# A change to a kernel

A Trainium2 kernel in raw Bass. Each change is traced through the code before it is run; then its result is given, and at the end why.

## The inputs

From the reference program:

~~~python
kernel_name = 'mk_vit_tower_d1_tok_img768_r4_ecd18a'
~~~

The reference program's inputs, by name, type and shape:

~~~text
x: float32 [2, 32, 128, 128]
L0_tok_conv_w: float32 [128, 32, 8, 8]
L0_tok_conv_b: float32 [128]
L0_tok_ln1_g: float32 [2, 128]
L0_tok_ln1_b: float32 [2, 128]
L0_tok_qkv_w: float32 [2, 128, 1536]
L0_tok_out_w: float32 [2, 512, 128]
L0_tok_out_b: float32 [2, 128]
L0_tok_ln2_g: float32 [2, 128]
L0_tok_ln2_b: float32 [2, 128]
L0_tok_ff1_w: float32 [2, 128, 512]
L0_tok_ff1_b: float32 [2, 512]
L0_tok_ff2_w: float32 [2, 512, 128]
L0_tok_ff2_b: float32 [2, 128]
L0_tok_lnf_g: float32 [128]
L0_tok_lnf_b: float32 [128]
L0_tok_head_w: float32 [128, 192]
L0_tok_head_b: float32 [192]
L0_attn_W_qkv: float32 [192, 576]
L0_attn_W_out: float32 [192, 192]
L0_attn_b_out: float32 [192]
L0_ffn_w_fc: float32 [768, 192]
L0_ffn_b_fc: float32 [768]
L0_ffn_w_proj: float32 [192, 768]
L0_ffn_b_proj: float32 [192]
L0_ffn_alpha_e: float32 [3]
L0_ffn_alpha_r: float32 [3]
~~~

## The kernel

This version passes the check below. Parts that the changes do not touch are left out, as marked.

~~~python
from contextlib import ExitStack
import numpy as np
import concourse.bass as bass
from concourse import mybir
F32 = mybir.dt.float32
F32R = mybir.dt.float32r
ALU = mybir.AluOpType
ACT = mybir.ActivationFunctionType
AX_X = mybir.AxisListType.X
P = 128
IMAGES, LAYERS = 2, 2
CHANNELS, SIDE, PATCH = 32, 128, 8
TOKENS = (SIDE // PATCH) ** 2
TILES = TOKENS // P
D = 128
KCONV = CHANNELS * PATCH * PATCH // P
HEADS, DH = 8, 64
INNER = HEADS * DH
PAIRS = INNER // P
FF = 512
FC = FF // P
E = 192
EC = 96
ECH = E // EC
H3, D3 = 12, 16
HMAX = 768
HC = HMAX // P
# ... lines 28 to 30 left out
HSEG, ESEG = HMAX // SEG, E // SEG
EPS_LN, EPS_Z = 1e-5, 1e-6
STEPS = IMAGES * LAYERS
COL = {}
# ... lines 35 to 44 left out
def build(nc, small, embed0, patches1, qkv_w, rest_w, rows, mix, fc_w, proj_w, head_w, aqkv_w, aout_w, out):
    with ExitStack() as ctx:
        def sb(name, shape, dt=F32):
            return ctx.enter_context(nc.sbuf_tensor(name, shape, dt))
        def sem(name):
            return ctx.enter_context(nc.semaphore(name))
        def sems(name):
            return [sem(f"{name}{i}") for i in range(IMAGES)]
# ... lines 53 to 57 left out
        ident = small_sb[:, 0:P]
        headmask = small_sb[0:EC, P:P + EC]
        def col(name, n=0, parts=P):
            at = P + EC + COL[name][0] + n
            return small_sb[0:parts, at:at + 1]
# ... lines 63 to 71 left out
        qkvw_parts = [parts(f"qkvw{l}", [P, 3 * INNER]) for l in range(LAYERS)]
        ff1w_parts = [parts(f"ff1w{l}", [P, FF]) for l in range(LAYERS)]
        aqkvw_parts = parts("aqkvw", [EC, ECH, 3 * E])
# ... lines 75 to 99 left out
        def ff2w(l, c):
            at = PAIRS * D + FF + c * D
# ... lines 102 to 106 left out
        hb = per_image("hb", [P, TILES, E])
# ... lines 108 to 111 left out
        xn = per_image("xn", [P, TILES, E])
        yT = per_image("yT", [P, TOKENS])
        yT_hi, yT_lo = (list(z) for z in zip(*(parts(f"yT{i}", [P, TOKENS]) for i in range(IMAGES))))
        yT3_hi, yT3_lo = (list(z) for z in zip(*(parts(f"yT3_{i}", [EC, ECH, TOKENS]) for i in range(IMAGES))))
        nkmax = per_image("nkmax", [P, PAIRS])
        kexp = shared("kexp", [P, PAIRS, TOKENS])
        ksum = per_image("ksum", [P, PAIRS])
        rksum = per_image("rksum", [P, PAIRS])
        ktok = shared("ktok", [P, TILES, INNER])
        vtok = shared("vtok", [P, TILES, INNER])
        nqmax = per_image("nqmax", [P, TILES, HEADS])
        q = shared("q", [P, TILES, INNER])
        qsum = per_image("qsum", [P, TILES, HEADS])
        rqsum = per_image("rqsum", [P, TILES, HEADS])
        qn = shared("qn", [P, TILES, INNER])
        qT = shared("qT", [P, TILES, INNER])
        ctxbd = shared("ctxbd", [P, PAIRS, P])
        cw = shared("cw", [P, PAIRS, D])
        hid = shared("hid", [P, FC, TOKENS])
# ... lines 131 to 136 left out
        hid3 = [patches1_sb[:, HC * i:HC * (i + 1), :] for i in range(IMAGES)]
        kv3 = per_image("kv3", [EC, ECH, EC])
# ... lines 139 to 141 left out
        qzT3 = per_image("qzT3", [EC, ECH, TOKENS])
        cw3 = per_image("cw3", [EC, ECH, E])
        outs = per_image("outs", [P, TILES, E])
# ... lines 145 to 150 stand in the diff
            + [f"qkv{l}" for l in range(LAYERS)] + [f"rest{l}" for l in range(LAYERS)])}
        consts_set = sem("consts_set")
        zeroed = sem("zeroed")
        alpha_ready = sem("alpha_ready")
        mix_psum = sem("mix_psum")
        mix_copied = sem("mix_copied")
        split_hi, split_lo = ({n: sem(f"{n}_{part}") for n in ("qkv0", "qkv1", "ff1_0", "ff1_1", "aqkv", "fc")}
                              for part in ("hi", "lo"))
        fc_mixed = sem("fc_mixed")
        mixed_weights = sem("mixed_weights")
        conv_done, embT_ready, emb_turned, x_ready = (sems(n) for n in ("conv_done", "embT_ready", "emb_turned", "x_ready"))
        stats_done, mv_done, var_ready, rstd_ready, xn_ready, turned, yT_ready, yT_hi_ready, yT_lo_ready = (
            sems(n) for n in ("stats_done", "mv_done", "var_ready", "rstd_ready", "xn_ready", "turned", "yT_ready",
                              "yT_hi_ready", "yT_lo_ready"))
# ... lines 165 to 170 stand in the diff
        q_turned, qT_ready, ctx_done, ctxbd_ready, cw_done, rksum_ready, cw_ready, att_done = (
            sems(n) for n in ("q_turned", "qT_ready", "ctx_done", "ctxbd_ready", "cw_done", "rksum_ready",
                              "cw_ready", "att_done"))
        x_mid, ff1_done, hid_ready, ff2_done, x_new = (
            sems(n) for n in ("x_mid", "ff1_done", "hid_ready", "ff2_done", "x_new"))
        h_ready, hb_ready, h2_ready, outs_ready, stored = (
            sems(n) for n in ("h_ready", "hb_ready", "h2_ready", "outs_ready", "stored"))
        head_done, qk3_done, v3_done, qk3m_ready, qk3e_ready, qk3_ready, v3_ready = (
            sem(n) for n in ("head_done", "qk3_done", "v3_done", "qk3m_ready", "qk3e_ready", "qk3_ready", "v3_ready"))
        kv3_done, kv3_ready, ksum3_ready, qks3_ready, den3_sum, den3_ready, z3_ready, qz3_ready = (
            sem(n) for n in ("kv3_done", "kv3_ready", "ksum3_ready", "qks3_ready", "den3_sum", "den3_ready",
                             "z3_ready", "qz3_ready"))
        cw3_done, cw3_ready, qz3_turned, qzT3_ready, out3_done, fc_done, hid3_ready, proj_done = (
            sem(n) for n in ("cw3_done", "cw3_ready", "qz3_turned", "qzT3_ready", "out3_done", "fc_done",
                             "hid3_ready", "proj_done"))
        def LN1(l):
            return 2 * l
        def LN2(l):
            return 2 * l + 1
        LNF, LN3, LN4 = 2 * LAYERS, 2 * LAYERS + 1, 2 * LAYERS + 2
        block = ctx.enter_context(nc.Block())
        @block.sync
        def _(sp):
            sp.dma_start(small_sb[:], small).then_inc(loaded["small"], 16)
            per = KCONV // CONV_PIECES
            half = KCONV // 2
            for j in range(CONV_PIECES):
                sp.dma_start(embed_sb[:, j * per:(j + 1) * per, :],
                             embed0[:, j * per:(j + 1) * per, :]).then_inc(loaded[f"embed{j}"], 16)
                if j == 0:
                    sp.dma_start(mix_sb[:], mix).then_inc(loaded["mix"], 16)
            sp.dma_start(patches1_sb[:, 0:half, :], patches1[:, 0:half, :]).then_inc(loaded["patches1a"], 16)
            sp.dma_start(qkvw[0][:], qkv_w[0]).then_inc(loaded["qkv0"], 16)
            sp.dma_start(patches1_sb[:, half:, :], patches1[:, half:, :]).then_inc(loaded["patches1b"], 16)
            sp.dma_start(restw[0][:], rest_w[0]).then_inc(loaded["rest0"], 16)
            sp.dma_start(rows_sb[:], rows.to_broadcast([P, NROW])).then_inc(loaded["rows"], 16)
            sp.dma_start(projw_raw[:], proj_w).then_inc(loaded["proj"], 16)
            sp.dma_start(restw[1][:], rest_w[1]).then_inc(loaded["rest1"], 16)
            sp.dma_start(headw[:], head_w).then_inc(loaded["head"], 16)
            sp.dma_start(aoutw[:], aout_w).then_inc(loaded["aout"], 16)
            sp.wait_ge(conv_done[0], 1)
            sp.wait_ge(conv_done[1], 1)
            sp.dma_start(qkvw[1], qkv_w[1]).then_inc(loaded["qkv1"], 16)
# ... lines 214 to 235 stand in the diff
                        pe.wait_ge(loaded[f"embed{c // (KCONV // CONV_PIECES)}"], 16)
                    if i == 1 and c % (KCONV // 2) == 0:
                        pe.wait_ge(loaded["patches1a" if c == 0 else "patches1b"], 16)
                    rhs = embed_sb[:, c, D:] if i == 0 else patches1_sb[:, c, :]
                    mm = nc.tensor.matmul(dst[:, 0:TOKENS], embed_sb[:, c, 0:D], rhs,
# ... lines 241 to 243 left out
            def embedding_to_tokens(i, dst):
                pe.wait_ge(embT_ready[i], 1)
                for t in range(TILES):
                    mm = nc.tensor.transpose(dst[:, t * D:(t + 1) * D], embT[i][:, t * P:(t + 1) * P], ident)
                mm.then_inc(emb_turned[i], 1)
            def turn_norm(i, n, dst):
                pe.wait_ge(xn_ready[i], n + 1)
                for t in range(TILES):
                    if n <= LNF:
# ... lines 253 to 284 stand in the diff
                    for c in range(PAIRS):
                        mm = nc.tensor.transpose(KB[t][:, c * P:(c + 1) * P], kexp[i][:, c, t * P:(t + 1) * P], ident)
                    mm.then_inc(k_turned[i], 1)
# ... lines 288 to 303 left out
            def turn_q(l, i):
                for t in range(TILES):
                    pe.wait_ge(qn_ready[i], TILES * l + t + 1)
                    for c in range(PAIRS):
                        mm = nc.tensor.transpose(QB[t][:, c * P:(c + 1) * P], qn[i][:, t, c * P:(c + 1) * P], ident)
# ... lines 309 to 315 left out
                                          cw[i][:, c, :], start=(c == 0), stop=(c == PAIRS - 1))
                if t == TILES - 1:
                    mm.then_inc(att_done[i], 1)
# ... lines 319 to 330 stand in the diff
                pe.wait_ge(hid_ready[i], FC * (l + 1))
                for t in range(TILES):
                    for c in range(FC):
                        mm = nc.tensor.matmul(SB_[:, t * D:(t + 1) * D], hid[i][:, c, t * P:(t + 1) * P],
                                              ff2w(l, c), start=(c == 0), stop=(c == FC - 1))
                mm.then_inc(ff2_done[i], 1)
            def mix_masks():
                pe.wait_ge(loaded["mix"], 16)
                pe.wait_ge(alpha_ready, 3)
                for c in range(ECH):
                    nc.tensor.matmul(SB_[0:EC, c * HSEG:(c + 1) * HSEG], alpha_mask_e[:, c * EC:(c + 1) * EC],
                                     mask_hseg, start=True, stop=True)
                for c in range(HC):
                    at = 64 + c * (ESEG + 1)
                    nc.tensor.matmul(SB_[:, at:at + ESEG + 1], mask_h[:, c * P:(c + 1) * P], alpha_eseg[:],
                                     start=True, stop=True)
                nc.tensor.matmul(SB_[:, 128:128 + E], alpha[:], mask_e, start=True, stop=True).then_inc(mix_psum, 1)
            def head(i):
                pe.wait_ge(loaded["head"], 16)
                pe.wait_ge(yT_ready[i], LNF + 1)
                if i:
                    pe.wait_ge(kv3_ready, 1)
                for t in range(TILES):
                    mm = nc.tensor.matmul(KB[0][:, t * E:(t + 1) * E], yT[i][:, t * P:(t + 1) * P], headw[:],
                                          start=True, stop=True)
                mm.then_inc(head_done, 1)
# ... lines 357 to 367 stand in the diff
                    pe.wait_ge(h2_ready[0], 1)
# ... lines 369 to 375 stand in the diff
                    mm = nc.tensor.matmul(KB[1][:, 0:E], ones[:], qk3[i][:, t, E:2 * E],
                                          start=(t == 0), stop=(t == TILES - 1))
                mm.then_inc(kv3_done, 1)
                pe.wait_ge(v3_ready, TILES * i + TILES)
                for c in range(ECH):
                    for t in range(TILES):
                        mm = nc.tensor.matmul(KB[0][0:EC, c * EC:(c + 1) * EC], v3[i][:, t, c * EC:(c + 1) * EC],
                                              qk3[i][:, t, E + c * EC:E + (c + 1) * EC],
                                              start=(t == 0), stop=(t == TILES - 1))
                mm.then_inc(kv3_done, 1)
            def context_out3(i):
                pe.wait_ge(loaded["aout"], 16)
                pe.wait_ge(kv3_ready, i + 1)
                for c in range(ECH):
                    mm = nc.tensor.matmul(VB[0][0:EC, c * E:(c + 1) * E], kv3[i][:, c, :], aoutw[:, c, :],
                                          start=True, stop=True)
                mm.then_inc(cw3_done, 1)
            def turn_q3(i):
                pe.wait_ge(qz3_ready, i + 1)
                for t in range(TILES):
                    for c in range(ECH):
                        at = c * TOKENS + t * P
                        mm = nc.tensor.transpose(QB[0][0:EC, at:at + P], qz3[i][:, t, c * EC:(c + 1) * EC], ident)
                mm.then_inc(qz3_turned, 1)
            def attend3(i):
                pe.wait_ge(cw3_ready, i + 1)
                pe.wait_ge(qzT3_ready, i + 1)
                for t in range(TILES):
                    for c in range(ECH):
                        mm = nc.tensor.matmul(VB[1][:, t * E:(t + 1) * E], qzT3[i][:, c, t * P:(t + 1) * P],
                                              cw3[i][:, c, :], start=(c == 0), stop=(c == ECH - 1))
                mm.then_inc(out3_done, 1)
            def fc3(i, g):
# ... lines 409 to 432 stand in the diff
            conv(0, KB[0])
            mix_masks()
            embedding_to_tokens(0, KB[1])
            conv(1, QB[0], 0, half)
            turn_norm(0, LN1(0), CB)
            for s in range(STEPS):
                l, i = divmod(s, IMAGES)
                lp, ip = divmod(s - 1, IMAGES)
                if s == 0:
                    conv(1, QB[0], half, KCONV)
# ... lines 443 to 445 left out
                qkv_q(l, i)
                if s:
                    turn_norm(ip, LN2(lp), SB_)
# ... lines 449 to 457 stand in the diff
                context_out(l, i)
                turn_q(l, i)
                attend(l, i, 0)
                turn_norm(1 - i, LN1((s + 1) // 2), CB)
                attend(l, i, 1)
# ... lines 463 to 469 stand in the diff
            context3(0)
            head(1)
# ... lines 472 to 480 stand in the diff
            fc3(0, 1)
            turn_q3(1)
# ... lines 483 to 492 stand in the diff
        def _(dve):
            def norm_stats(i, n, src, width, ready, count):
                dve.wait_ge(ready, count)
                for t in range(TILES):
                    nc.vector.bn_stats(stats[i][:, t, :], src[:, t, 0:width]).then_inc(stats_done[i], 1)
# ... lines 498 to 501 left out
                nc.vector.tensor_scalar(var[i][:], mv[i][:, :, 1], EPS_LN, None, ALU.add).then_inc(var_ready[i], 1)
            def norm_apply(i, n, src, width):
                dve.wait_ge(rstd_ready[i], n + 1)
                for t in range(TILES):
                    last = nc.vector.tensor_scalar(xn[i][:, t, 0:width], src[:, t, 0:width], mv[i][:, t, 0:1],
                                                   rstd[i][:, t:t + 1], ALU.subtract, ALU.mult)
# ... lines 508 to 527 stand in the diff
                nc.vector.tensor_tensor(lo, raw, hi.bitcast(F32), ALU.subtract).then_inc(split_lo[name], 1)
            def x_from_embedding(i, bankof):
                dve.wait_ge(emb_turned[i], 1)
                nc.vector.tensor_copy(x[i][:].rearrange("p t d -> p (t d)"),
                                      bankof[:, 0:TILES * D]).then_inc(x_ready[i], 1)
            def k_max(l, i):
                for b in range(2):
                    dve.wait_ge(k_done[i], 2 * l + b + 1)
                    nc.vector.tensor_reduce(nkmax[i][:, 2 * b:2 * b + 2],
                                            KB[b][:].rearrange("p (c t) -> p c t", c=2), AX_X, ALU.max,
                                            negate=True).then_inc(nkmax_ready[i], 1)
            def q_max(l, i, t):
                dve.wait_ge(q_done[i], TILES * l + t + 1)
                nc.vector.tensor_reduce(nqmax[i][:, t, :], QB[t][:].rearrange("p (h d) -> p h d", h=HEADS),
                                        AX_X, ALU.max, negate=True).then_inc(nqmax_ready[i], 1)
            def q_shift(l, i, t):
                dve.wait_ge(nqmax_ready[i], TILES * l + t + 1)
                nc.vector.tensor_tensor(q[i][:, t, :].rearrange("p (h d) -> p h d", h=HEADS),
                                        QB[t][:].rearrange("p (h d) -> p h d", h=HEADS),
                                        nqmax[i][:, t, :].unsqueeze(2).to_broadcast([P, HEADS, DH]),
                                        ALU.add).then_inc(qsub_ready[i], 1)
            def q_sum(l, i, t):
                dve.wait_ge(qexp_ready[i], TILES * l + t + 1)
                nc.vector.tensor_reduce(qsum[i][:, t, :], q[i][:, t, :].rearrange("p (h d) -> p h d", h=HEADS),
                                        AX_X, ALU.add).then_inc(qsum_ready[i], 1)
# ... lines 553 to 555 left out
            def k_to_sbuf(l, i, t):
                dve.wait_ge(k_turned[i], TILES * l + 1)
                nc.vector.tensor_copy(ktok[i][:, t, :], KB[t][:]).then_inc(ktok_ready[i], 1)
# ... lines 559 to 561 left out
            def context_scaled(l, i):
                dve.wait_ge(cw_done[i], l + 1)
                dve.wait_ge(rksum_ready[i], l + 1)
                nc.vector.scalar_tensor_tensor(out=cw[i][:], in0=VB[1][:].rearrange("p (c d) -> p c d", c=PAIRS),
                                               scalar=DH ** -0.5, in1=rksum[i][:].unsqueeze(2).to_broadcast([P, PAIRS, D]),
                                               op0=ALU.mult, op1=ALU.mult).then_inc(cw_ready[i], 1)
            def add_attention(l, i):
                dve.wait_ge(att_done[i], l + 1)
                dve.wait_ge(xb_ready[i], 2 * l + 1)
                nc.vector.tensor_tensor(x[i][:].rearrange("p t d -> p (t d)"), VB[0][:, 0:TILES * D],
                                        xb[i][:].rearrange("p t d -> p (t d)"), ALU.add).then_inc(x_mid[i], 1)
            def add_ff(l, i):
                dve.wait_ge(ff2_done[i], l + 1)
                dve.wait_ge(xb_ready[i], 2 * l + 2)
                nc.vector.tensor_tensor(x[i][:].rearrange("p t d -> p (t d)"), SB_[:, 0:TILES * D],
                                        xb[i][:].rearrange("p t d -> p (t d)"), ALU.add).then_inc(x_new[i], 1)
            def bias_row(name):
                return rows_sb[:, ROW[name]:ROW[name] + E].unsqueeze(1).to_broadcast([P, TILES, E])
            def h_from_head(i):
                dve.wait_ge(head_done, i + 1)
                dve.wait_ge(loaded["rows"], 16)
                nc.vector.tensor_tensor(h[i][:], KB[0][:, 0:TILES * E].rearrange("p (t e) -> p t e", t=TILES),
                                        bias_row("head_b"), ALU.add).then_inc(h_ready[i], 1)
            def phi3_min(i, t):
                dve.wait_ge(qk3_done, TILES * i + t + 1)
                nc.vector.tensor_scalar(qk3m[i][:, t, :], QB[t][:, 0:2 * E], 0.0, None,
                                        ALU.min).then_inc(qk3m_ready, 1)
            def phi3_sum(i, t):
                dve.wait_ge(qk3e_ready, TILES * i + t + 1)
                nc.vector.scalar_tensor_tensor(out=qk3[i][:, t, :], in0=QB[t][:, 0:2 * E], scalar=0.0,
                                               in1=qk3e[i][:, t, :], op0=ALU.max, op1=ALU.add).then_inc(qk3_ready, 1)
            def k3_sums(i):
                dve.wait_ge(kv3_done, 2 * i + 1)
                nc.vector.tensor_scalar(ksum3[i][:], KB[1][:, 0:E], 1.0, None, ALU.add).then_inc(ksum3_ready, 1)
                dve.wait_ge(ksum3_ready, i + 1)
                nc.vector.tensor_tensor(qks3[i], qk3[i][:, :, 0:E],
                                        ksum3[i][:].unsqueeze(1).to_broadcast([P, TILES, E]),
                                        ALU.mult).then_inc(qks3_ready, 1)
                dve.wait_ge(qks3_ready, i + 1)
                nc.vector.tensor_reduce(den3[i][:],
                                        qks3[i].rearrange("p t (h d) -> p t h d", d=D3),
                                        AX_X, ALU.add).then_inc(den3_sum, 1)
                dve.wait_ge(den3_sum, i + 1)
                nc.vector.tensor_scalar(den3[i][:], den3[i][:], EPS_Z, None, ALU.add).then_inc(den3_ready, 1)
            def z3_apply(i):
# ... lines 607 to 609 left out
                nc.vector.tensor_tensor(qz3[i].rearrange("p t (h d) -> p t h d", d=D3), qk3_q(i),
                                        z3[i][:].unsqueeze(3).to_broadcast([P, TILES, H3, D3]), ALU.mult).then_inc(qz3_ready, 1)
            def qk3_q(i):
                return qk3[i][:, :, 0:E].rearrange("p t (h d) -> p t h d", d=D3)
            def kv3_masked(i):
                dve.wait_ge(kv3_done, 2 * i + 2)
# ... lines 616 to 635 stand in the diff
            dve.wait_ge(loaded["mix"], 16)
            dve.wait_ge(consts_set, 1)
            nc.vector.tensor_scalar(alpha[:], ones[0:MIX, :], alpha_e, alpha_r, ALU.mult, ALU.mult).then_inc(alpha_ready, 1)
            nc.vector.tensor_scalar(alpha_mask_e[:], mask_e, alpha_e, alpha_r, ALU.mult, ALU.mult).then_inc(alpha_ready, 1)
            nc.vector.tensor_scalar(alpha_eseg[:, 0:ESEG], mask_eseg, alpha_e, alpha_r, ALU.mult, ALU.mult)
            nc.vector.tensor_scalar(alpha_eseg[:, ESEG:], ones[0:MIX, 0:1], alpha_e, alpha_r,
                                    ALU.mult, ALU.mult).then_inc(alpha_ready, 1)
            x_from_embedding(0, KB[1])
            norm_stats(0, LN1(0), x[0], D, x_ready[0], 1)
            for n, third in enumerate((1, 0, 2)):
                at = slice(third * INNER, (third + 1) * INNER)
# ... lines 647 to 653 stand in the diff
                lp, ip = divmod(s - 1, IMAGES)
                if s:
                    add_attention(lp, ip)
                    norm_stats(ip, LN2(lp), x[ip], D, x_mid[ip], lp + 1)
                k_max(l, i)
                if s:
                    norm_apply(ip, LN2(lp), x[ip], D)
                q_max(l, i, 0)
# ... lines 662 to 677 stand in the diff
                q_inverse_sum(l, i, 1)
                if s:
                    add_ff(lp, ip)
                    norm_stats(ip, LN1(lp + 1), x[ip], D, x_new[ip], lp + 1)
                else:
                    norm_stats(1, LN1(0), x[1], D, x_ready[1], 1)
                context_scaled(l, i)
                norm_apply(1 - i, LN1((s + 1) // 2), x[1 - i], D)
                last = s == STEPS - 1
# ... lines 687 to 693 stand in the diff
            h_from_head(0)
# ... lines 695 to 704 stand in the diff
                phi3_min(0, t)
            norm_apply(1, LNF, x[1], D)
            norm_out(1, LNF, CB, col("lnf_g"), col("lnf_b"))
            for t in range(TILES):
                phi3_sum(0, t)
            kv3_masked(0)
            k3_sums(0)
            h_from_head(1)
# ... lines 713 to 720 stand in the diff
                phi3_min(1, t)
# ... lines 722 to 737 stand in the diff
            def embedding_bias(i, bankof):
                act.wait_ge(conv_done[i], 1)
                nc.scalar.activation(embT[i][:], bankof[:, 0:TOKENS], ACT.Identity,
                                     bias=col("conv_b")).then_inc(embT_ready[i], 1)
            def copy_masks():
                act.wait_ge(mix_psum, 1)
                nc.scalar.activation(fc_mix[:].rearrange("p c s -> p (c s)"), SB_[0:EC, 0:ECH * HSEG],
                                     ACT.Copy).then_inc(mix_copied, 1)
# ... lines 746 to 751 stand in the diff
                for c in range(PAIRS):
                    act.wait_ge(nkmax_ready[i], 2 * l + c // 2 + 1)
                    nc.scalar.activation(kexp[i][:, c, :], KB[c // 2][:, (c % 2) * TOKENS:(c % 2 + 1) * TOKENS],
                                         ACT.Exp, bias=nkmax[i][:, c:c + 1],
# ... lines 756 to 759 left out
            def v_to_sbuf(l, i, t):
                act.wait_ge(v_done[i], TILES * l + t + 1)
                nc.scalar.activation(vtok[i][:, t, :], VB[t][:], ACT.Copy).then_inc(vtok_ready[i], 1)
            def k_to_sbuf(l, i, t):
                act.wait_ge(k_turned[i], TILES * l + t + 1)
                nc.scalar.activation(ktok[i][:, t, :], KB[t][:], ACT.Copy).then_inc(ktok_odd_ready[i], 1)
            def context_blocks(l, i):
                act.wait_ge(ctx_done[i], l + 1)
                act.wait_ge(zeroed, 1)
                for a in range(2):
                    src = VB[0][a * DH:(a + 1) * DH, :].rearrange("p (c d) -> p c d", c=PAIRS)
                    nc.scalar.activation(ctxbd[i][a * DH:(a + 1) * DH, :, a * DH:(a + 1) * DH],
                                         src[:, :, a * DH:(a + 1) * DH], ACT.Copy).then_inc(ctxbd_ready[i], 1)
            def q_to_sbuf(l, i, t):
                act.wait_ge(q_turned[i], TILES * l + t + 1)
                nc.scalar.activation(qT[i][:, t, :], QB[t][:], ACT.Copy).then_inc(qT_ready[i], 1)
            def gelu(l, i):
                for c in range(FC):
                    act.wait_ge(ff1_done[i], 2 * l + c // 2 + 1)
                    src = (SB_ if c < 2 else CB)
                    nc.scalar.activation(hid[i][:, c, :], src[:, (c % 2) * TOKENS:(c % 2 + 1) * TOKENS], ACT.Gelu,
                                         bias=col("ff1_b", l * FC + c)).then_inc(hid_ready[i], 1)
# ... lines 782 to 784 left out
            def v3_to_sbuf(i):
                for t in range(TILES):
                    act.wait_ge(v3_done, TILES * i + t + 1)
                    nc.scalar.activation(v3[i][:, t, :], VB[t][:, 0:E], ACT.Copy).then_inc(v3_ready, 1)
            def context3_to_sbuf(i):
                act.wait_ge(cw3_done, i + 1)
                nc.scalar.activation(cw3[i][:].rearrange("p c e -> p (c e)"), VB[0][0:EC, 0:ECH * E],
                                     ACT.Copy).then_inc(cw3_ready, 1)
            def gelu3(i, first, last):
# ... lines 794 to 800 stand in the diff
            embedding_bias(0, KB[0])
            copy_masks()
            act.wait_ge(loaded["qkv0"], 16)
            for third in (1, 0, 2):
                at = slice(third * INNER, (third + 1) * INNER)
                weight_high_part("qkv0", qkvw[0][:, at], qkvw_parts[0][0][:, at])
            embedding_bias(1, QB[0])
            for s in range(STEPS):
                l, i = divmod(s, IMAGES)
                lp, ip = divmod(s - 1, IMAGES)
                k_exp(l, i)
# ... lines 812 to 819 stand in the diff
                for t in range(TILES):
                    q_to_sbuf(l, i, t)
                if s < LAYERS:
                    act.wait_ge(loaded[f"rest{s}"], 16)
                    weight_high_part(f"ff1_{s}", ff1w_all(s), ff1w_parts[s][0][:])
                if s == 0:
                    act.wait_ge(loaded["qkv1"], 16)
                    for third in (1, 0, 2):
                        at = slice(third * INNER, (third + 1) * INNER)
                        weight_high_part("qkv1", qkvw[1][:, at], qkvw_parts[1][0][:, at])
                if s == 2:
                    act.wait_ge(loaded["aqkv"], 16)
                    weight_high_part("aqkv", aqkvw, aqkvw_parts[0][:])
                    act.wait_ge(fc_mixed, 1)
# ... lines 834 to 849 stand in the diff
            def rsqrt(i, n):
                pool.wait_ge(var_ready[i], n + 1)
                nc.gpsimd.tensor_tensor(rstd[i][:], var[i][:], minus_half[:], ALU.pow).then_inc(rstd_ready[i], 1)
            def add_bias(i, name, l, ready, count):
                pool.wait_ge(loaded["rows"], 16)
                pool.wait_ge(ready, count)
                at = ROW[name] + l * D
                nc.gpsimd.tensor_tensor(xb[i][:], x[i][:], rows_sb[:, at:at + D].unsqueeze(1).to_broadcast([P, TILES, D]),
                                        ALU.add).then_inc(xb_ready[i], 1)
            def normalise_q(l, i, t):
                pool.wait_ge(rqsum_ready[i], TILES * l + t + 1)
                nc.gpsimd.tensor_tensor(qn[i][:, t, :].rearrange("p (h d) -> p h d", h=HEADS),
                                        q[i][:, t, :].rearrange("p (h d) -> p h d", h=HEADS),
                                        rqsum[i][:, t, :].unsqueeze(2).to_broadcast([P, HEADS, DH]),
                                        ALU.mult).then_inc(qn_ready[i], 1)
            def add_bias3(i, which, row, ready):
                pool.wait_ge(ready, 1)
                nc.gpsimd.tensor_tensor(hb[i][:], h[i][:], row.unsqueeze(1).to_broadcast([P, TILES, E]),
                                        ALU.add).then_inc(hb_ready[i], 1)
            def mix_biases():
                pool.wait_ge(mix_copied, 3)
                pool.wait_ge(loaded["rows"], 16)
                b_fc = small_sb[:, P + EC + COL["b_fc"][0]:P + EC + COL["b_fc"][0] + HC]
                nc.gpsimd.tensor_tensor(fcb[:], proj_mix[:, :, ESEG], b_fc, ALU.mult)
                nc.gpsimd.tensor_tensor(projb[:], projb[:], rows_sb[:, ROW["b_proj"]:ROW["b_proj"] + E],
                                        ALU.mult).then_inc(mixed_weights, 1)
            def mix_fc():
                pool.wait_ge(loaded["fc"], 16)
                for c in range(ECH):
                    view = fcw[:, c, :].rearrange("p (s n) -> p s n", n=SEG)
                    last = nc.gpsimd.tensor_tensor(view, view, fc_mix[:, c, :].unsqueeze(2).to_broadcast([EC, HSEG, SEG]),
                                                   ALU.mult)
                last.then_inc(fc_mixed, 1)
            def mix_proj():
                pool.wait_ge(loaded["proj"], 16)
                for c in range(HC):
# ... lines 886 to 890 left out
            def weight_low_part(name, n, raw, hi, lo):
                pool.wait_ge(split_hi[name], n)
                nc.gpsimd.tensor_tensor(lo, raw, hi.bitcast(F32), ALU.subtract).then_inc(split_lo[name], 1)
# ... lines 894 to 896 left out
            def third(w, n):
                at = (1, 0, 2)[n] * INNER
# ... lines 899 to 901 left out
            for s in range(STEPS):
                l, i = divmod(s, IMAGES)
                lp, ip = divmod(s - 1, IMAGES)
# ... lines 905 to 987 left out
~~~

## The check

Each version is built for the chip and then run in the instruction-level simulator with its race detector on. The run must end, and the outputs must be finite and agree with the reference within bounds. A version can fail by a data race, a semaphore race, a deadlock, NaN or inf, wrong values, a read of memory that it has not written, or a refusal by the build. The simulator fills memory that was never written with NaN and refuses most reads of bytes that still belong to an earlier tile.

## Change 1, to the kernel above

~~~diff
--- before.py
+++ after.py
@@ -145,6 +145,8 @@
         bank = [ctx.enter_context(nc.psum_tensor(f"bank{i}", [P, 512], F32)) for i in range(8)]
         KB, QB, VB = bank[0:2], bank[2:4], bank[4:6]
         SB_, CB = bank[6], bank[7]
+        T3, T4 = [KB[1], KB[0]], [SB_, CB]
+        FB = [KB[0], KB[1], CB]
         loaded = {n: sem(f"loaded_{n}") for n in (
             ["small", "mix", "rows", "fc", "proj", "head", "aqkv", "aout", "patches1a", "patches1b"]
             + [f"embed{j}" for j in range(CONV_PIECES)]
@@ -165,6 +167,7 @@
         xb_ready, k_done, nkmax_ready, kexp_ready, k_turned, ktok_ready, ktok_odd_ready = (
             sems(n) for n in ("xb_ready", "k_done", "nkmax_ready", "kexp_ready", "k_turned", "ktok_ready",
                               "ktok_odd_ready"))
+        yT3_hi0_ready = sem("yT3_hi0_ready")
         v_done, vtok_ready, q_done, nqmax_ready, qsub_ready, qexp_ready, qsum_ready, rqsum_ready, qn_ready = (
             sems(n) for n in ("v_done", "vtok_ready", "q_done", "nqmax_ready", "qsub_ready", "qexp_ready",
                               "qsum_ready", "rqsum_ready", "qn_ready"))
@@ -214,22 +217,25 @@
             sp.dma_start(aqkvw, aqkv_w).then_inc(loaded["aqkv"], 16)
             sp.dma_start(fcw_raw, fc_w).then_inc(loaded["fc"], 16)
             for i in range(IMAGES):
-                sp.wait_ge(outs_ready[i], 1)
-                sp.dma_start(out[i], outs[i][:]).then_inc(stored[i], 16)
+                for t in range(TILES):
+                    sp.wait_ge(outs_ready[i], t + 1)
+                    sp.dma_start(out[i, :, t, :], outs[i][:, t, :]).then_inc(stored[i], 16)
             for i in range(IMAGES):
-                sp.wait_ge(stored[i], 16)
+                sp.wait_ge(stored[i], 16 * TILES)
         @block.tensor
         def _(pe):
-            def split_product(order, dst, left, right, chunks):
+            def split_product(order, dst, left, right, chunks, low):
                 for k, (a, b) in enumerate(order):
+                    if k == len(order) - 1:
+                        pe.wait_ge(*low)
                     for n in range(chunks):
                         mm = nc.tensor.matmul(dst, left(a, n), right(b, n), start=(k == 0 and n == 0),
                                               stop=(k == len(order) - 1 and n == chunks - 1))
                 return mm
-            def weight_left(dst, left, right, chunks=1):
-                return split_product([(0, 0), (1, 0), (0, 1)], dst, left, right, chunks)
-            def weight_right(dst, left, right, chunks=1):
-                return split_product([(0, 0), (0, 1), (1, 0)], dst, left, right, chunks)
+            def weight_left(dst, left, right, low, chunks=1):
+                return split_product([(0, 0), (1, 0), (0, 1)], dst, left, right, chunks, low)
+            def weight_right(dst, left, right, low, chunks=1):
+                return split_product([(0, 0), (0, 1), (1, 0)], dst, left, right, chunks, low)
             def conv(i, dst, first=0, last=KCONV):
                 for c in range(first, last):
                     if i == 0 and c % (KCONV // CONV_PIECES) == 0:
@@ -253,32 +259,33 @@
                         mm = nc.tensor.transpose(dst[:, t * P:(t + 1) * P], xn[i][:, t, 0:D], ident)
                     else:
                         for c in range(ECH):
-                            at = c * TOKENS + t * P
-                            mm = nc.tensor.transpose(dst[0:EC, at:at + P], xn[i][:, t, c * EC:(c + 1) * EC], ident)
+                            mm = nc.tensor.transpose(dst[c][0:EC, t * P:(t + 1) * P], xn[i][:, t, c * EC:(c + 1) * EC], ident)
                 mm.then_inc(turned[i], 1)
             def qkv_k(l, i):
                 pe.wait_ge(split_lo[f"qkv{l}"], 1)
                 pe.wait_ge(yT_hi_ready[i], LN1(l) + 1)
-                pe.wait_ge(yT_lo_ready[i], LN1(l) + 1)
                 for b in range(2):
                     for c in range(2):
                         at = INNER + (2 * b + c) * P
                         mm = weight_left(KB[b][:, c * TOKENS:(c + 1) * TOKENS],
                                          lambda part, n: qkvw_parts[l][part][:, at:at + P],
-                                         lambda part, n: (yT_hi, yT_lo)[part][i][:])
+                                         lambda part, n: (yT_hi, yT_lo)[part][i][:],
+                                         (yT_lo_ready[i], LN1(l) + 1))
                     mm.then_inc(k_done[i], 1)
             def qkv_q(l, i):
                 pe.wait_ge(split_lo[f"qkv{l}"], 2)
                 for t in range(TILES):
                     weight_right(QB[t][:], lambda part, n: (yT_hi, yT_lo)[part][i][:, t * P:(t + 1) * P],
-                                 lambda part, n: qkvw_parts[l][part][:, 0:INNER]).then_inc(q_done[i], 1)
+                                 lambda part, n: qkvw_parts[l][part][:, 0:INNER],
+                                 (yT_lo_ready[i], LN1(l) + 1)).then_inc(q_done[i], 1)
             def qkv_v(l, i):
                 pe.wait_ge(split_lo[f"qkv{l}"], 3)
                 if l or i:
                     pe.wait_ge(x_mid[1 - i], l + i)
                 for t in range(TILES):
                     weight_right(VB[t][:], lambda part, n: (yT_hi, yT_lo)[part][i][:, t * P:(t + 1) * P],
-                                 lambda part, n: qkvw_parts[l][part][:, 2 * INNER:3 * INNER]).then_inc(v_done[i], 1)
+                                 lambda part, n: qkvw_parts[l][part][:, 2 * INNER:3 * INNER],
+                                 (yT_lo_ready[i], LN1(l) + 1)).then_inc(v_done[i], 1)
             def turn_k(l, i):
                 pe.wait_ge(kexp_ready[i], PAIRS * (l + 1))
                 for t in range(TILES):
@@ -319,12 +326,13 @@
             def ff1(l, i):
                 pe.wait_ge(split_lo[f"ff1_{l}"], 1)
                 pe.wait_ge(yT_hi_ready[i], LN2(l) + 1)
-                pe.wait_ge(yT_lo_ready[i], LN2(l) + 1)
+                pe.wait_ge(yT_ready[i], LN2(l) + 1)
                 for c in range(FC):
                     dst = (SB_ if c < 2 else CB)
                     mm = weight_left(dst[:, (c % 2) * TOKENS:(c % 2 + 1) * TOKENS],
                                      lambda part, n: ff1w_parts[l][part][:, c * P:(c + 1) * P],
-                                     lambda part, n: (yT_hi, yT_lo)[part][i][:])
+                                     lambda part, n: (yT_hi, yT_lo)[part][i][:],
+                                     (yT_lo_ready[i], LN2(l) + 1))
                     if c % 2:
                         mm.then_inc(ff1_done[i], 1)
             def ff2(l, i):
@@ -357,11 +365,12 @@
             def qkv3(i):
                 pe.wait_ge(split_lo["aqkv"], 1)
                 pe.wait_ge(yT_hi_ready[i], LN3)
-                pe.wait_ge(yT_lo_ready[i], LN3)
+                pe.wait_ge(yT3_hi0_ready, i + 1)
                 for t in range(TILES):
                     weight_right(QB[t][:, 0:2 * E],
                                  lambda part, c: (yT3_hi, yT3_lo)[part][i][:, c, t * P:(t + 1) * P],
-                                 lambda part, c: aqkvw_parts[part][:, c, 0:2 * E], ECH).then_inc(qk3_done, 1)
+                                 lambda part, c: aqkvw_parts[part][:, c, 0:2 * E],
+                                 (yT_lo_ready[i], LN3), ECH).then_inc(qk3_done, 1)
                 if i == 0:
                     pe.wait_ge(x_mid[1], LAYERS)
                 else:
@@ -369,7 +378,8 @@
                 for t in range(TILES):
                     weight_right(VB[t][:, 0:E],
                                  lambda part, c: (yT3_hi, yT3_lo)[part][i][:, c, t * P:(t + 1) * P],
-                                 lambda part, c: aqkvw_parts[part][:, c, 2 * E:3 * E], ECH).then_inc(v3_done, 1)
+                                 lambda part, c: aqkvw_parts[part][:, c, 2 * E:3 * E],
+                                 (yT_lo_ready[i], LN3), ECH).then_inc(v3_done, 1)
             def context3(i):
                 pe.wait_ge(qk3_ready, TILES * i + TILES)
                 for t in range(TILES):
@@ -409,24 +419,28 @@
                 if g == 0:
                     pe.wait_ge(split_lo["fc"], ECH)
                     pe.wait_ge(yT_hi_ready[i], LN4)
-                    pe.wait_ge(yT_lo_ready[i], LN4)
-                if g == 2:
-                    pe.wait_ge(hid3_ready, HC * i + 2)
-                dst = (SB_, CB, SB_)[g]
+                    pe.wait_ge(yT3_hi0_ready, IMAGES + i + 1)
+                if g == 1 and i == 0:
+                    pe.wait_ge(ksum3_ready, IMAGES)
+                dst = FB[g]
                 for j in range(2):
                     hc = 2 * g + j
                     mm = weight_left(dst[:, j * TOKENS:(j + 1) * TOKENS],
                                      lambda part, c: fcw_parts[part][:, c, hc * P:(hc + 1) * P],
-                                     lambda part, c: (yT3_hi, yT3_lo)[part][i][:, c, :], ECH)
+                                     lambda part, c: (yT3_hi, yT3_lo)[part][i][:, c, :],
+                                     (yT_lo_ready[i], LN4), ECH)
                 mm.then_inc(fc_done, 1)
             def proj3(i):
                 pe.wait_ge(mixed_weights, 2)
-                pe.wait_ge(hid3_ready, HC * i + HC)
-                for t in range(TILES):
-                    for c in range(HC):
-                        mm = nc.tensor.matmul(CB[:, t * E:(t + 1) * E], hid3[i][:, c, t * P:(t + 1) * P],
+                if i:
+                    pe.wait_ge(outs_ready[0], TILES)
+                for c in range(HC):
+                    pe.wait_ge(hid3_ready, HC * i + c + 1)
+                    for t in range(TILES):
+                        mm = nc.tensor.matmul(QB[t][:, 0:E], hid3[i][:, c, t * P:(t + 1) * P],
                                               projw[:, c, :], start=(c == 0), stop=(c == HC - 1))
-                mm.then_inc(proj_done, 1)
+                        if c == HC - 1:
+                            mm.then_inc(proj_done, 1)
             half = KCONV // 2
             pe.wait_ge(loaded["small"], 16)
             pe.wait_ge(consts_set, 1)
@@ -449,9 +463,9 @@
                 else:
                     embedding_to_tokens(1, CB)
                 qkv_v(l, i)
+                turn_k(l, i)
                 if s:
                     ff1(lp, ip)
-                turn_k(l, i)
                 context(l, i)
                 if s:
                     ff2(lp, ip)
@@ -463,7 +477,7 @@
             head(0)
             turn_norm(1, LN2(1), SB_)
             ff1(1, 1)
-            turn_norm(0, LN3, KB[1])
+            turn_norm(0, LN3, T3)
             ff2(1, 1)
             qkv3(0)
             turn_norm(1, LNF, CB)
@@ -472,9 +486,9 @@
             context_out3(0)
             turn_q3(0)
             attend3(0)
-            turn_norm(1, LN3, KB[1])
+            turn_norm(1, LN3, T3)
             qkv3(1)
-            turn_norm(0, LN4, SB_)
+            turn_norm(0, LN4, T4)
             context3(1)
             context_out3(1)
             fc3(0, 0)
@@ -483,10 +497,8 @@
             attend3(1)
             fc3(0, 2)
             proj3(0)
-            turn_norm(1, LN4, SB_)
+            turn_norm(1, LN4, T4)
             for g in range(3):
-                if g == 1:
-                    pe.wait_ge(outs_ready[0], 1)
                 fc3(1, g)
             proj3(1)
         @block.vector
@@ -508,20 +520,23 @@
                 last.then_inc(xn_ready[i], 1)
             def norm_out(i, n, bankof, g, b):
                 dve.wait_ge(turned[i], n + 1)
+                if n != LNF:
+                    nc.vector.tensor_scalar(yT_hi[i][:], bankof[:, 0:TOKENS], g, b, ALU.mult,
+                                            ALU.add).then_inc(yT_hi_ready[i], 1)
                 nc.vector.tensor_scalar(yT[i][:], bankof[:, 0:TOKENS], g, b, ALU.mult, ALU.add).then_inc(yT_ready[i], 1)
-            def norm_out_hi(i, n):
+            def norm_out_lo(i, n):
                 dve.wait_ge(yT_ready[i], n + 1)
-                nc.vector.tensor_copy(yT_hi[i][:], yT[i][:]).then_inc(yT_hi_ready[i], 1)
-            def norm_out_lo(i, n):
                 dve.wait_ge(yT_hi_ready[i], n + 1)
                 nc.vector.tensor_tensor(yT_lo[i][:], yT[i][:], yT_hi[i][:].bitcast(F32),
                                         ALU.subtract).then_inc(yT_lo_ready[i], 1)
-            def norm_out3(i, n, bankof):
+            def norm_out3(i, n, banks):
                 dve.wait_ge(turned[i], n + 1)
-                src = bankof[0:EC, 0:ECH * TOKENS].rearrange("p (c t) -> p c t", c=ECH)
-                nc.vector.tensor_copy(yT3_hi[i][:], src).then_inc(yT_hi_ready[i], 1)
+                nc.vector.tensor_copy(yT3_hi[i][:, 0, :], banks[0][0:EC, 0:TOKENS]).then_inc(yT3_hi0_ready, 1)
+                dve.wait_ge(yT3_hi0_ready, IMAGES * (n - LN3) + i + 1)
+                nc.vector.tensor_tensor(yT3_lo[i][:, 0, :], banks[0][0:EC, 0:TOKENS], yT3_hi[i][:, 0, :].bitcast(F32),
+                                        ALU.subtract)
                 dve.wait_ge(yT_hi_ready[i], n)
-                nc.vector.tensor_tensor(yT3_lo[i][:], src, yT3_hi[i][:].bitcast(F32),
+                nc.vector.tensor_tensor(yT3_lo[i][:, 1, :], banks[1][0:EC, 0:TOKENS], yT3_hi[i][:, 1, :].bitcast(F32),
                                         ALU.subtract).then_inc(yT_lo_ready[i], 1)
             def weight_low_part(name, n, raw, hi, lo):
                 dve.wait_ge(split_hi[name], n)
@@ -616,20 +631,17 @@
                 nc.vector.tensor_tensor(kv3[i][:], KB[0][0:EC, 0:ECH * EC].rearrange("p (c e) -> p c e", c=ECH),
                                         headmask.unsqueeze(1).to_broadcast([EC, ECH, EC]),
                                         ALU.mult).then_inc(kv3_ready, 1)
-            def q3_to_sbuf(i):
-                dve.wait_ge(qz3_turned, i + 1)
-                nc.vector.tensor_copy(qzT3[i][:].rearrange("p c t -> p (c t)"),
-                                      QB[0][0:EC, 0:ECH * TOKENS]).then_inc(qzT3_ready, 1)
             def add_attention3(i):
                 dve.wait_ge(out3_done, i + 1)
                 dve.wait_ge(hb_ready[i], 1)
                 nc.vector.tensor_tensor(h[i][:].rearrange("p t e -> p (t e)"), VB[1][:, 0:TILES * E],
                                         hb[i][:].rearrange("p t e -> p (t e)"), ALU.add).then_inc(h2_ready[i], 1)
             def add_ff3(i):
-                dve.wait_ge(proj_done, i + 1)
                 dve.wait_ge(hb_ready[i], 2)
-                nc.vector.tensor_tensor(outs[i][:].rearrange("p t e -> p (t e)"), CB[:, 0:TILES * E],
-                                        hb[i][:].rearrange("p t e -> p (t e)"), ALU.add).then_inc(outs_ready[i], 1)
+                for t in range(TILES):
+                    dve.wait_ge(proj_done, TILES * i + t + 1)
+                    nc.vector.tensor_tensor(outs[i][:, t, :], QB[t][:, 0:E], hb[i][:, t, :],
+                                            ALU.add).then_inc(outs_ready[i], 1)
             nc.vector.memset(ones[:], 1.0).then_inc(consts_set, 1)
             nc.vector.memset(minus_half[:], -0.5).then_inc(consts_set, 1)
             nc.vector.memset(ctxbd[0][:], 0.0).then_inc(zeroed, 1)
@@ -647,7 +659,6 @@
                 weight_low_part("qkv0", n + 1, qkvw[0][:, at], qkvw_parts[0][0][:, at], qkvw_parts[0][1][:, at])
             norm_apply(0, LN1(0), x[0], D)
             norm_out(0, LN1(0), CB, col("ln1_g", 0), col("ln1_b", 0))
-            norm_out_hi(0, LN1(0))
             norm_out_lo(0, LN1(0))
             for s in range(STEPS):
                 l, i = divmod(s, IMAGES)
@@ -662,16 +673,14 @@
                 if s:
                     norm_out(ip, LN2(lp), SB_, col("ln2_g", lp), col("ln2_b", lp))
                 q_shift(l, i, 0)
-                if s:
-                    norm_out_hi(ip, LN2(lp))
                 q_max(l, i, 1)
                 if s:
                     norm_out_lo(ip, LN2(lp))
                 q_shift(l, i, 1)
                 if s == 0:
                     x_from_embedding(1, CB)
+                k_to_sbuf(l, i, 0)
                 q_sum(l, i, 0)
-                k_to_sbuf(l, i, 0)
                 q_inverse_sum(l, i, 0)
                 q_sum(l, i, 1)
                 k_inverse_sum(l, i)
@@ -687,7 +696,6 @@
                 g, b = ("lnf_g", "lnf_b") if last else ("ln1_g", "ln1_b")
                 norm_out(1 - i, LN1((s + 1) // 2), CB, col(g, (s + 1) // 2 % LAYERS), col(b, (s + 1) // 2 % LAYERS))
                 if not last:
-                    norm_out_hi(1 - i, LN1((s + 1) // 2))
                     norm_out_lo(1 - i, LN1((s + 1) // 2))
             add_attention(1, 1)
             norm_stats(1, LN2(1), x[1], D, x_mid[1], LAYERS)
@@ -695,10 +703,9 @@
             norm_stats(0, LN3, h[0], E, h_ready[0], 1)
             norm_apply(1, LN2(1), x[1], D)
             norm_out(1, LN2(1), SB_, col("ln2_g", 1), col("ln2_b", 1))
-            norm_out_hi(1, LN2(1))
             norm_out_lo(1, LN2(1))
             norm_apply(0, LN3, h[0], E)
-            norm_out3(0, LN3, KB[1])
+            norm_out3(0, LN3, T3)
             add_ff(1, 1)
             norm_stats(1, LNF, x[1], D, x_new[1], LAYERS)
             for t in range(TILES):
@@ -713,8 +720,7 @@
             norm_stats(1, LN3, h[1], E, h_ready[1], 1)
             z3_apply(0)
             norm_apply(1, LN3, h[1], E)
-            q3_to_sbuf(0)
-            norm_out3(1, LN3, KB[1])
+            norm_out3(1, LN3, T3)
             add_attention3(0)
             norm_stats(0, LN4, h[0], E, h2_ready[0], 1)
             for t in range(TILES):
@@ -722,16 +728,15 @@
             norm_apply(0, LN4, h[0], E)
             for t in range(TILES):
                 phi3_sum(1, t)
-            norm_out3(0, LN4, SB_)
+            norm_out3(0, LN4, T4)
             kv3_masked(1)
             k3_sums(1)
             z3_apply(1)
-            q3_to_sbuf(1)
             add_attention3(1)
             norm_stats(1, LN4, h[1], E, h2_ready[1], 1)
             norm_apply(1, LN4, h[1], E)
             add_ff3(0)
-            norm_out3(1, LN4, SB_)
+            norm_out3(1, LN4, T4)
             add_ff3(1)
         @block.scalar
         def _(act):
@@ -746,6 +751,14 @@
                 nc.scalar.activation(proj_mix[:].rearrange("p c s -> p (c s)"), SB_[:, 64:64 + HC * (ESEG + 1)],
                                      ACT.Copy).then_inc(mix_copied, 1)
                 nc.scalar.activation(projb[:], SB_[:, 128:128 + E], ACT.Copy).then_inc(mix_copied, 1)
+            def norm_out3_hi1(i, n, banks):
+                act.wait_ge(turned[i], n + 1)
+                nc.scalar.activation(yT3_hi[i][:, 1, :], banks[1][0:EC, 0:TOKENS],
+                                     ACT.Copy).then_inc(yT_hi_ready[i], 1)
+            def q3_to_sbuf(i):
+                act.wait_ge(qz3_turned, i + 1)
+                nc.scalar.activation(qzT3[i][:].rearrange("p c t -> p (c t)"),
+                                     QB[0][0:EC, 0:ECH * TOKENS], ACT.Copy).then_inc(qzT3_ready, 1)
             def weight_high_part(name, raw, hi):
                 nc.scalar.activation(hi, raw, ACT.Copy).then_inc(split_hi[name], 1)
             def k_exp(l, i):
@@ -794,7 +807,7 @@
                 act.wait_ge(mixed_weights, 1)
                 for hc in range(first, last):
                     act.wait_ge(fc_done, HC // 2 * i + hc // 2 + 1)
-                    src = (SB_, CB, SB_)[hc // 2]
+                    src = FB[hc // 2]
                     nc.scalar.activation(hid3[i][:, hc, :], src[:, (hc % 2) * TOKENS:(hc % 2 + 1) * TOKENS],
                                          ACT.Gelu_apprx_tanh, bias=fcb[:, hc:hc + 1]).then_inc(hid3_ready, 1)
             act.wait_ge(loaded["small"], 16)
@@ -812,8 +825,8 @@
                 q_exp(l, i, 0)
                 for t in range(TILES):
                     v_to_sbuf(l, i, t)
+                k_to_sbuf(l, i, 1)
                 q_exp(l, i, 1)
-                k_to_sbuf(l, i, 1)
                 if s:
                     gelu(lp, ip)
                 context_blocks(l, i)
@@ -834,16 +847,22 @@
                     for c in range(ECH):
                         weight_high_part("fc", fcw[:, c, :], fcw_parts[0][:, c, :])
             gelu(1, 1)
+            norm_out3_hi1(0, LN3, T3)
             for t in range(TILES):
                 phi3_exp(0, t)
             v3_to_sbuf(0)
             context3_to_sbuf(0)
+            q3_to_sbuf(0)
+            norm_out3_hi1(1, LN3, T3)
             for t in range(TILES):
                 phi3_exp(1, t)
             v3_to_sbuf(1)
+            norm_out3_hi1(0, LN4, T4)
             context3_to_sbuf(1)
             gelu3(0, 0, 4)
+            q3_to_sbuf(1)
             gelu3(0, 4, HC)
+            norm_out3_hi1(1, LN4, T4)
             gelu3(1, 0, HC)
         @block.gpsimd
         def _(pool):
~~~

### Trace

1. The hunks in order.
- New bank lists: `T3 = [KB[1], KB[0]]`, `T4 = [SB_, CB]`, `FB = [KB[0], KB[1], CB]`; new semaphore `yT3_hi0_ready`.
- Stores go per tile; the final wait is `16 * TILES`.
- `split_product` waits on `low` before its third pass; `qkv_k`, `qkv_q`, `qkv_v`, `ff1`, `qkv3`, `fc3` pass `yT_lo_ready` that way.
- `turn_norm` for LN3/LN4 writes chunk c to `dst[c]`.
- `ff1` gains `yT_ready`; `qkv3` and `fc3` gain `yT3_hi0_ready`.
- `fc3` writes `FB[g]`, loses the `hid3_ready` wait, gains `ksum3_ready`; `proj3` writes `QB[t]`.
- `turn_k` moves before `ff1`; the `outs_ready[0]` wait before `fc3(1, 1)` moves into `proj3(1)`.
- DVE: `norm_out` writes `yT_hi` from PSUM; `norm_out3` is split by chunk; `q3_to_sbuf` goes to ScalarE; `add_ff3` runs per tile.
- ScalarE: `norm_out3_hi1`, `q3_to_sbuf`, `gelu3` from `FB`; `k_to_sbuf` moves ahead on both engines.

2. Counts. TILES = 2. Per image `yT_hi_ready` gets 4 from n = 0..3, none at LNF = 4, a 5th at LN3 = 5 and a 6th at LN4 = 6. The waits `LN3`, `LN4` and `n` in `norm_out3` match. `yT_lo_ready` counts alike. `yT3_hi0_ready` rises in DVE order (0,LN3)=1, (1,LN3)=2, (0,LN4)=3, (1,LN4)=4; the DVE wait `2*(n-5)+i+1`, `qkv3`'s `i + 1` and `fc3`'s `2+i+1` give these values. `proj_done` reaches 1, 2 then 3, 4, as `TILES*i+t+1` asks. `stored[i]` is waited only at its full 32.

3. The low wait. In `weight_left` pass (0,1) takes `right` part 1, the `yT_lo`; in `weight_right` pass (1,0) takes `left` part 1, again `yT_lo`. Both are k = 2, behind `pe.wait_ge(*low)`. In `norm_out3` the chunk-0 low write has no increment; the chunk-1 write behind it on the same DVE queue carries it, and the Trainium skill (PSUM — Partial Sum Buffer) states that the VectorE queue is strict FIFO. It warns too that two engines on one bank and quadrant at once collide, so banks are followed below.

4. Does `qkv_k` start too early? It waits `yT_hi_ready` only and writes KB, while `norm_out`'s second instruction still reads CB: different banks. `ff1` writes SB_, which `norm_out` reads twice; `pe.wait_ge(yT_ready[i], LN2(l) + 1)` covers the second read. CB in `ff1` was last read by the `norm_out` whose `yT_lo_ready` this step's `qkv_k` waited on, because `norm_out_lo` waits `yT_ready` first.

5. Reorder in the loop. PE: `turn_k`, `ff1`. DVE: `norm_out_lo(ip)`, `q_shift(1)`, `k_to_sbuf(0)`. ScalarE: `k_exp`, `q_exp(0)`, `v_to_sbuf`, `k_to_sbuf(1)`, `q_exp(1)`, `gelu`. `turn_k` needs `kexp_ready`, which needs `k_max`; both precede any wait on `k_turned`. No cycle forms. DVE reads KB[0] after `k_turned` 1 while PE writes KB[1]; ScalarE reads KB[1] after count 2.

6. `turn_norm(0, LN3, T3)` writes KB[1] and now KB[0]. KB[0] holds `head(0)`, read by `h_from_head(0)`; `xn_ready[0] >= 6` follows through `h_ready`, stats and `norm_apply`. DVE reads KB[1], ScalarE reads KB[0]; DVE reads KB[0] only after `dve.wait_ge(yT_hi_ready[i], n)`. `context3(0)` rewrites both banks after `qkv3(0)`, which waited `yT_lo_ready[0] >= 5`. For image 1, `kv3_masked(0)`, `k3_sums(0)`, `h_from_head(1)` precede `norm_apply(1, LN3)` on DVE, so `xn_ready[1] >= 6` covers them.

7. Moved `q3_to_sbuf(0)`. ScalarE reads QB[0]; the next writer is `qkv3(1)`, behind `attend3(0)`, which holds `pe.wait_ge(qzT3_ready, i + 1)`. Likewise `attend3(1)` stands before `proj3(0)` writes QB[0]. QB[1] was last read by `phi3_sum(1, 1)`, covered by `qk3_ready >= 4` in `context3(1)`. ScalarE order `q3_to_sbuf(0)`, `norm_out3_hi1(1, LN3)` follows PE order `turn_q3(0)`, `turn_norm(1, LN3)`; `z3_apply(0)` lines 607 to 609 are left out.

8. `turn_norm(0, LN4, T4)` writes SB_ and CB. SB_ was read by `add_ff(1, 1)`, CB by `norm_out(1, LNF)`, both on DVE before `norm_apply(0, LN4)`. ScalarE's `gelu(1, 1)` reads were covered by `ff2(1, 1)`'s `hid_ready` wait. ScalarE runs `v3_to_sbuf(1)` before `norm_out3_hi1(0, LN4)`; `v3_done` comes from `qkv3(1)`, earlier on PE than this turn, so nothing blocks.

9. `fc3(0, g)`. g=0 writes KB[0], last read by `kv3_masked(1)`; `context_out3(1)` waits `kv3_ready >= 2` just before. g=1 writes KB[1], read by the first op of `k3_sums(1)`; `ksum3_ready >= 2` closes it, and `k3_sums(1)` needs only `kv3_done >= 3`. g=2 writes CB, read by `norm_out3_hi1(0, LN4)` and the chunk-1 subtract; g=0 already waited `yT_hi_ready[0] >= 6` and `yT_lo_ready[0] >= 6`. ScalarE `gelu3(0,0,4)` needs `fc_done` 1, 2, both before `turn_q3(1)` needs anything from ScalarE beyond earlier work; `q3_to_sbuf(1)` then frees `attend3(1)`, and `fc3(0,2)` feeds `gelu3(0,4,6)`.

10. `proj3`. Each t has its own bank, so two open groups never share a zero region; `start` at c = 0 per bank. E = 192 columns fit. At c = 5, t=0 increments and DVE may read QB[0] while PE writes QB[1]: separate banks. `proj3(1)` rewrites QB[0], QB[1] after `outs_ready[0] >= 2`, raised by both reads of `add_ff3(0)`.

11. Image 1 tail. `turn_norm(1, LN4, T4)` writes CB, last read by `gelu3(0, 4, 6)`; `proj3(0)` waited `hid3_ready >= 6`. The old DVE read of CB in `add_ff3(0)` is gone. `fc3(1,0)` and `fc3(1,1)` write KB[0], KB[1], whose gelu reads the same wait covers. `fc3(1,2)` writes CB after `yT_lo_ready[1] >= 6`. DVE order `norm_apply(1, LN4)`, `add_ff3(0)`, `norm_out3(1, LN4)` waits on `proj_done` 1, 2 then `turned[1] >= 7`, in PE order. The removed waits (`hid3_ready` at g=2, `outs_ready[0]` at g=1) guarded SB_ and CB reuse that no longer occurs.

12. Operands. `yT_hi` is written by `tensor_scalar` from PSUM with two pointer scalars, and `yT3_hi[:, 1, :]` by a ScalarE Copy; `weight_high_part` writes a `parts` high half by that same Copy. Each subtract has one PSUM input. `yT_lo = yT - yT_hi` still sums back to `yT`, since it reads the stored high bits. The body of `parts` and the shape of `out` are left out; `out[i, :, t, :]` fits a tensor whose `out[i]` took `[P, TILES, E]`. The Trainium skill does not say whether `tensor_scalar` may write a float32r output. One semaphore is added. The new `yT_hi` write follows `turned`, which PE raises after the earlier readers of `yT_hi`.

13. Weighing. No certain fault appears. Open points: the unsignalled chunk-0 `yT3_lo` write, closed by the later DVE increment of `yT_lo_ready` in the same queue; the `tensor_scalar` output type; bank reuse. The riskiest new access is `fc3(0, 1)` writing KB[1], closed by `pe.wait_ge(ksum3_ready, IMAGES)`. The version is expected to pass; a data race would be the likeliest failure otherwise.

Verdict before the run: it passes the check (chance of passing: 75 in 100).

### Result

The version passed the check.

## Why change 1 passed

A near version failed with a data race:

~~~text
PsumBankConflict: PSUM bank conflict (core 0): Activation READ(bank7) and the earlier DVE READ(bank7) both use PSUM bank 7, partitions 0-31, and nothing orders them: the earlier instruction is DVE instruction #19 and engine Activation is only synchronized with DVE instructions through #18.
[cut]
~~~

From that version to this one (the hunks that bear on the fault; 12 others are left out):

~~~diff
--- before.py
+++ after.py
@@ -146,5 +146,6 @@
         KB, QB, VB = bank[0:2], bank[2:4], bank[4:6]
         SB_, CB = bank[6], bank[7]
-        FB = [CB, KB[0], KB[1]]
+        T3, T4 = [KB[1], KB[0]], [SB_, CB]
+        FB = [KB[0], KB[1], CB]
         loaded = {n: sem(f"loaded_{n}") for n in (
             ["small", "mix", "rows", "fc", "proj", "head", "aqkv", "aout", "patches1a", "patches1b"]
@@ -259,6 +260,5 @@
                     else:
                         for c in range(ECH):
-                            at = c * TOKENS + t * P
-                            mm = nc.tensor.transpose(dst[0:EC, at:at + P], xn[i][:, t, c * EC:(c + 1) * EC], ident)
+                            mm = nc.tensor.transpose(dst[c][0:EC, t * P:(t + 1) * P], xn[i][:, t, c * EC:(c + 1) * EC], ident)
                 mm.then_inc(turned[i], 1)
             def qkv_k(l, i):
@@ -525,11 +530,12 @@
                 nc.vector.tensor_tensor(yT_lo[i][:], yT[i][:], yT_hi[i][:].bitcast(F32),
                                         ALU.subtract).then_inc(yT_lo_ready[i], 1)
-            def norm_out3(i, n, bankof):
+            def norm_out3(i, n, banks):
                 dve.wait_ge(turned[i], n + 1)
-                src = bankof[0:EC, 0:ECH * TOKENS].rearrange("p (c t) -> p c t", c=ECH)
-                nc.vector.tensor_copy(yT3_hi[i][:, 0, :], src[:, 0, :]).then_inc(yT3_hi0_ready, 1)
+                nc.vector.tensor_copy(yT3_hi[i][:, 0, :], banks[0][0:EC, 0:TOKENS]).then_inc(yT3_hi0_ready, 1)
                 dve.wait_ge(yT3_hi0_ready, IMAGES * (n - LN3) + i + 1)
+                nc.vector.tensor_tensor(yT3_lo[i][:, 0, :], banks[0][0:EC, 0:TOKENS], yT3_hi[i][:, 0, :].bitcast(F32),
+                                        ALU.subtract)
                 dve.wait_ge(yT_hi_ready[i], n)
-                nc.vector.tensor_tensor(yT3_lo[i][:], src, yT3_hi[i][:].bitcast(F32),
+                nc.vector.tensor_tensor(yT3_lo[i][:, 1, :], banks[1][0:EC, 0:TOKENS], yT3_hi[i][:, 1, :].bitcast(F32),
                                         ALU.subtract).then_inc(yT_lo_ready[i], 1)
             def weight_low_part(name, n, raw, hi, lo):
@@ -700,5 +706,5 @@
             norm_out_lo(1, LN2(1))
             norm_apply(0, LN3, h[0], E)
-            norm_out3(0, LN3, KB[1])
+            norm_out3(0, LN3, T3)
             add_ff(1, 1)
             norm_stats(1, LNF, x[1], D, x_new[1], LAYERS)
@@ -746,11 +752,7 @@
                                      ACT.Copy).then_inc(mix_copied, 1)
                 nc.scalar.activation(projb[:], SB_[:, 128:128 + E], ACT.Copy).then_inc(mix_copied, 1)
-            def norm_out_hi(i, n, bankof, g, b):
+            def norm_out3_hi1(i, n, banks):
                 act.wait_ge(turned[i], n + 1)
-                nc.scalar.activation(yT_hi[i][:], bankof[:, 0:TOKENS], ACT.Identity, bias=b,
-                                     scale=g).then_inc(yT_hi_ready[i], 1)
-            def norm_out3_hi1(i, n, bankof):
-                act.wait_ge(turned[i], n + 1)
-                nc.scalar.activation(yT3_hi[i][:, 1, :], bankof[0:EC, TOKENS:2 * TOKENS],
+                nc.scalar.activation(yT3_hi[i][:, 1, :], banks[1][0:EC, 0:TOKENS],
                                      ACT.Copy).then_inc(yT_hi_ready[i], 1)
             def q3_to_sbuf(i):
@@ -816,5 +818,4 @@
                 at = slice(third * INNER, (third + 1) * INNER)
                 weight_high_part("qkv0", qkvw[0][:, at], qkvw_parts[0][0][:, at])
-            norm_out_hi(0, LN1(0), CB, col("ln1_g", 0), col("ln1_b", 0))
             embedding_bias(1, QB[0])
             for s in range(STEPS):
~~~

The weak spot is the layer-norm output, where a high part and a full or low part both come from a PSUM bank that PE has just turned. The rule, from the Trainium skill (PSUM — Partial Sum Buffer), is that two engines on one bank and quadrant at once collide, reads against reads included; the message applies the same rule.

The near version made the high part on ScalarE: `norm_out_hi` read `bankof[:, 0:TOKENS]` after only `act.wait_ge(turned[i], n + 1)`, and DVE's `norm_out` read that bank after the same `turned` count. The message names an Activation read and a DVE read of bank 7, and `CB = bank[7]`. It gives no function names; the pair is likely `norm_out_hi(0, LN1(0), CB, ...)` against `norm_out(0, LN1(0), CB, ...)`. The kernel before the change kept both on DVE and copied `yT_hi` from SBUF.

This version deletes the ScalarE function and writes `yT_hi` by `tensor_scalar` inside `norm_out` under `if n != LNF:`, so one engine reads the bank. For LN3 and LN4, where the near version's engines shared one bank (that conflict was not run), the transposes now go to `dst[c]`. ScalarE reads `banks[1]`, DVE reads `banks[0]`, and DVE reaches `banks[1]` only behind `dve.wait_ge(yT_hi_ready[i], n)`. The pass says nothing about the chip.

The trace in hindsight. Steps 4 and 6 decided it: step 4 had both reads in `norm_out` on DVE, and step 6 found the split banks and `dve.wait_ge(yT_hi_ready[i], n)`. Step 12's "Each subtract has one PSUM input" is false for `norm_out_lo`, whose two inputs `yT` and `yT_hi` are both in SBUF. Step 4's cover for CB by "this step's `qkv_k`" does not reach the tail's `ff1(1, 1)`: there CB was last read by `norm_out(0, LNF)`, which raises no `yT_lo_ready`, and the `yT_ready` wait in `head(0)` covers it. Step 13 named `fc3(0, 1)` as riskiest, while the near run broke at the two-engine read of bank 7.

The result settles, for the build and simulator only, that `tensor_scalar` may write `yT_hi` and that the race detector accepts the unsignalled chunk-0 `yT3_lo` write. Step 3 rested that on FIFO order; on the chip it is not run. Steps 7 (`z3_apply`) and 12 (`parts`, the shape of `out`) rested on left-out lines.

To carry over. When a PSUM evacuation is split between ScalarE and VectorE, check that the two never read the same bank and quadrant on the producer's semaphore alone: give each its own bank, or have one wait on the other's increment.
